# A change to a kernel

A Trainium2 kernel in Tile. Each change is traced through the code before it is run; then its result is given, and at the end why.

## The inputs

The reference program's inputs, by name, type and shape:

~~~text
r_user_embedding: float32 [1024, 128]
r_item_historical_embedding: float32 [1024, 100, 128]
r_item_embedding: float32 [1024, 128]
r_mask: int32 [1024, 100]
r_sequential_length: int32 [1024]
L0_rec_gru_Wih: float32 [384, 128]
L0_rec_gru_Whh: float32 [384, 128]
L0_rec_gru_bih: float32 [384]
L0_rec_gru_bhh: float32 [384]
L0_rec_att_W0: float32 [80, 512]
L0_rec_att_b0: float32 [80]
L0_rec_att_W1: float32 [40, 80]
L0_rec_att_b1: float32 [40]
L0_rec_att_W2: float32 [1, 40]
L0_rec_att_b2: float32 [1]
L0_rec_aug_Wr: float32 [128, 256]
L0_rec_aug_br: float32 [128]
L0_rec_aug_Wu: float32 [128, 256]
L0_rec_aug_bu: float32 [128]
L0_rec_aug_Wh: float32 [128, 256]
L0_rec_aug_bh: float32 [128]
L0_rec_ph_W0: float32 [200, 640]
L0_rec_ph_b0: float32 [200]
L0_rec_ph_W1: float32 [80, 200]
L0_rec_ph_b1: float32 [80]
L0_rec_ph_W2: float32 [1, 80]
L0_rec_ph_b2: float32 [1]
~~~

## The kernel

This version passes the check below. Parts that the changes do not touch are left out, as marked.

~~~python
from contextlib import ExitStack
import concourse.bass as bass
import concourse.tile as tile
from concourse import mybir
from concourse.bass import ts
from concourse.masks import make_identity
from concourse._compat import with_exitstack
F32 = mybir.dt.float32
BF16 = mybir.dt.bfloat16
I32 = mybir.dt.int32
U8 = mybir.dt.uint8
AF = mybir.ActivationFunctionType
ALU = mybir.AluOpType
AX = mybir.AxisListType
PSUM = bass.MemoryType.PSUM
DRAM = bass.MemoryType.DRAM
P = 128
B = 1024
T = 100
HB = 512
NH = B // HB
NG = B // P
GH = HB // P
R = 32
KH = HB // R
NK = B // R
A0, A1 = 80, 40
M0, M1 = 200, 80
MC = 100
QA, QB = (2, 3), (3, 2)
F1 = tuple(
    ((slice(R * a, R * a + R), slice(0, R)), (slice(R * b, R * b + A1 - R), slice(R, A1)))
    for a, b in zip(QA, QB)
)
SC = tuple(R * b + A1 - R for b in QB)
F0 = tuple(
    ((slice(0, 2 * R), slice(0, 2 * R)), (slice(s + 1, s + 1 + A0 - 2 * R), slice(2 * R, A0)))
    for s in SC
)
ENDS = (*range(8, 81, 8), 86, 90, 93, 96, 98, T)
G = 4
WHOLE = 1
READ = [G] * WHOLE + [2 * G] * ((T - WHOLE * G) // (2 * G))
READ += [T - sum(READ)] * (sum(READ) < T)
FIRST = [sum(READ[:q]) for q in range(len(READ))]
# ... lines 46 to 52 stand in the diff
    for lines in LINES
]
ALIVE = [[min(HB, 2 * -(-r // (2 * EIGHTH))) for r in room] for room in ROOM] + [[HB] * T]
WIDTHS = [[max(LEAST, n) for n in alive] for alive in ALIVE]
FREE_BANK, EARLY_BANKS, LATE_BANKS = 6, (2, 5, 6, 0), (3, 4, 1)
PR = P // NH
BQ = B // (P // R)
HALF_TIME = T // 2
@with_exitstack
def kernel_body(ctx: ExitStack, tc: tile.TileContext, a: dict, out: bass.AP):
    nc = tc.nc
    const = ctx.enter_context(tc.tile_pool(name="const", bufs=1))
    dram = ctx.enter_context(tc.tile_pool(name="dram", bufs=1, space=DRAM))
    keys_d = [
        dram.tile([B, n * P] if q < WHOLE else [NK * P, n * R], F32, name=f"keys_d{q}")
        for q, n in enumerate(READ)
    ]
    mask_d = dram.tile([T, B], BF16, name="mask_d")
# ... lines 71 to 77 stand in the diff
    def load(name, shape, src=None, dt=F32):
        t = const.tile(shape, dt, name=name)
        nc.sync.dma_start(out=t, in_=a[name] if src is None else src)
        return t
    ident = const.tile([P, P], F32, name="ident")
    item = const.tile([P, B], F32, name="item")
    hist = const.tile([P, B], F32, name="hist")
    pooled = const.tile([P, NK, R], F32, name="pooled")
    idx = const.tile([P, GH, NH * 2], I32, name="idx")
    idx_k = const.tile([P, KH, NH], I32, name="idx_k")
    idx_p = const.tile([P, HB // PR], I32, name="idx_p")
    h_all = const.tile([P, NH, HB], F32, name="h_all")
    h3 = [h_all[:, i, :] for i in range(NH)]
    mid = ctx.enter_context(tc.tile_pool(name="mid", bufs=2))
    kx = ctx.enter_context(tc.tile_pool(name="kx", bufs=NH))
    later = {}
    def gather(dst, src, g, i):
        nc.gpsimd.indirect_dma_start(
            out=dst,
            out_offset=None,
            in_=src,
            in_offset=bass.IndirectOffsetOnAxis(ap=idx[:, g, 2 * i : 2 * i + 1], axis=0),
        )
    rows = {}
    def load_rows(q, i, width, tiles):
        n = READ[q]
        if q < WHOLE:
            r = rows[q, i] = tiles.tile([P, GH, n * P], F32, tag="once", name="rows")
            for g in range(GH):
                gather(r[:, g, :], keys_d[q], g, i)
                yield
            return
        parts, tag = (2, "kt") if tiles is kx else (1, "rows")
        some = [
            tiles.tile([P, KH // parts, n * R], F32, tag=tag, name="rows") for _ in range(parts)
# ... lines 113 to 129 stand in the diff
    def gru_phase(pools):
        wih = const.tile([P, 3, P], F32, name="wih")
        nc.sync.dma_start(out=wih, in_=a["wih"])
        xp = pools.enter_context(tc.tile_pool(name="xp", bufs=8))
        x_first = xp.tile([P, HB], F32, name="x")
        nc.scalar.dma_start(out=x_first, in_=a["hist_x"][0][:, :HB])
        bih = load("bih", [P, 3])
        bhh = load("bhh", [P, 3])
        x_second = xp.tile([P, HB], F32, name="x")
        nc.scalar.dma_start(out=x_second, in_=a["hist_x"][0][:, HB:])
        whh = load("whh", [P, 3, P])
        nc.sync.dma_start(out=item, in_=a["item"])
        pre = pools.enter_context(tc.tile_pool(name="pre", bufs=1))
        brz = const.tile([P, 2], F32, name="brz")
        nc.gpsimd.memset(hist, 0.0)
        table = pre.tile([P, 1], F32, name="table")
        nc.scalar.activation(table, hist[:, 0:1], AF.Sigmoid)
        wk, wkq, wq, w12, bm = [], [], [], [], []
        for i in range(NH):
            for l, n in ((wk, "wk"), (wkq, "wkq"), (wq, "wq"), (w12, "w12_")):
                l.append(const.tile([P, P], F32, name=f"{n}{i}"))
                nc.gpsimd.memset(l[i], 0.0)
# ... lines 152 to 157 left out
        q0 = pre.tile([P, B], F32, name="q0")
        hp = pools.enter_context(tc.tile_pool(name="hp", bufs=5))
        wp = pools.enter_context(tc.tile_pool(name="wp", bufs=2))
        sp = pools.enter_context(tc.tile_pool(name="sp", bufs=2))
        kp = pools.enter_context(tc.tile_pool(name="kp", bufs=3 * NH))
        ps = pools.enter_context(tc.tile_pool(name="ps", bufs=6, space=PSUM))
        pa = pools.enter_context(tc.tile_pool(name="pa", bufs=2, space=PSUM))
        idle = wp.tile([P, HB], F32, tag="kq", name="idle", bufs=2 * NH)
        nc.vector.memset(idle, 0.0)
        for _ in range(2):
            p = pa.tile([P, HB], F32, tag="a", name="pd")
            for q in range(P // R):
                nc.tensor.matmul(
                    p[ts(q, R), :], lhsT=idle[:, ts(q, R)], rhs=idle, start=True, stop=True
# ... lines 172 to 188 left out
        def item_part():
            for i in range(NH):
                pq = ps.tile([P, HB], F32, tag="g", name="pq")
                nc.tensor.matmul(
                    pq, lhsT=wq[i], rhs=item[:, ts(i, HB)], start=True, stop=True
                )
                nc.scalar.activation(q0[:, ts(i, HB)], pq, AF.Identity, bias=bm[i])
        def load_later():
            once = dict(tag="once")
            mask_ti = mid.tile([T, B], I32, name="mask_ti", **once)
            nc.sync.dma_start(out=mask_ti, in_=a["mask_ti"])
            nc.sync.dma_start(
                out=early_d.rearrange("(p c) o -> p (c o)", p=P), in_=hist[:, : B // P]
            )
            yield
            mask_tb = mid.tile([T, B], BF16, name="mask_tb", **once)
            nc.scalar.copy(mask_tb, mask_ti)
            nc.sync.dma_start(out=mask_d, in_=mask_tb)
            yield
            on = pre.tile([P, NK, T], U8, name="on")
            later["on"] = on
            for i in reversed(range(NH)):
                mask_i = mid.tile([P, KH, T], I32, name="mask_i", **once)
                for p in range(0, P, R):
                    nc.sync.dma_start(
                        out=mask_i[p : p + R],
                        in_=a["mask"][ts(i, HB), :].rearrange("(k r) t -> r k t", r=R),
                    )
                yield
                nc.vector.tensor_scalar(
                    on[:, ts(i, KH), :], mask_i, 1.0, None, ALU.is_equal
# ... lines 220 to 227 left out
            for j, lines in enumerate(LINES):
                rooms.append(pre.tile([1, T], I32, name=f"room_i{j}"))
                ends = [t0 for t0, _, _ in lines[1:]] + [T]
                for (t0, n, fall), t1 in zip(lines, ends):
                    nc.gpsimd.iota(
                        rooms[-1][:, t0:t1],
                        pattern=[[-NH * fall, t1 - t0]],
                        base=NH * (EIGHTH * (HB + n) - fall * t0),
                        channel_multiplier=0,
                    )
            yield
            length = pre.tile([P, NG], F32, name="length")
            nc.scalar.copy(length, len_i)
            step = pre.tile([P, T], F32, name="step")
            nc.scalar.copy(step, step_i)
            own = pre.tile([P, NG], F32, name="own")
            nc.scalar.copy(own, ids[:, :, 0])
            room = []
            for j, room_i in enumerate(rooms):
                room.append(pre.tile([1, T], F32, name=f"room{j}"))
                nc.scalar.copy(room[-1], room_i)
            yield
# ... lines 250 to 261 left out
            len_r = mid.tile([P, B], I32, name="len_r", **once)
            nc.sync.dma_start(out=len_r, in_=a["len_i"].partition_broadcast(P))
            yield
# ... lines 265 to 284 left out
            yield
            order = mid.tile([P, B], F32, name="order", **once)
            nc.scalar.copy(order, len_r)
            yield
            row = mid.tile([P, B], F32, name="row", **once)
            nc.gpsimd.iota(
                row,
                pattern=[[1, B]],
# ... lines 293 to 296 left out
            yield
            nc.vector.scalar_tensor_tensor(
                out=order, in0=order, scalar=float(B), in1=row, op0=ALU.mult, op1=ALU.subtract
            )
            yield
# ... lines 302 to 311 left out
            yield
# ... lines 313 to 317 left out
            nc.vector.scalar_tensor_tensor(
                out=own, in0=length, scalar=float(B), in1=own, op0=ALU.mult, op1=ALU.subtract
            )
            yield
            rank = pre.tile([P, NG], F32, name="rank")
            rank_i = pre.tile([P, NG], I32, name="rank_i")
            for g in range(NG):
                above = mid.tile([P, B], F32, name="above", **once)
# ... lines 326 to 334 left out
                yield
            nc.vector.tensor_copy(rank_i, rank)
            for g in range(NG):
                nc.gpsimd.indirect_dma_start(
                    out=inv_d,
                    out_offset=bass.IndirectOffsetOnAxis(ap=rank_i[:, g : g + 1], axis=0),
                    in_=ids[:, g, :],
                    in_offset=None,
                )
                yield
            yield
# ... lines 346 to 348 left out
            for i in range(NH):
                nc.sync.dma_start(
                    out=idx_p[ts(i, PR), :].unsqueeze(2),
                    in_=inv_d.rearrange("(g r i) o -> i r g o", r=PR, i=NH)[i][:, :, 0:1],
                )
            place_i = pre.tile([P, KH, NH, 2], I32, name="place_i")
# ... lines 355 to 363 left out
            make_identity(nc, ident)
            yield
            nc.vector.tensor_scalar(idx_k, place_i[:, :, :, 1], quarter, None, ALU.add)
            last = pre.tile([P, NK], F32, name="last")
            nc.scalar.copy(last, len_k)
            column = pre.tile([P, R], F32, name="column")
            nc.vector.tensor_scalar(column, step[:, :R], quarter, None, ALU.add)
            yield
# ... lines 372 to 378 left out
            later["used"] = used
            yield
            for n, shape in (
                ("wr", [P, 2, P]),
                ("wu", [P, 2, P]),
# ... lines 384 to 392 left out
            ):
                later[n] = load(n, shape)
                if len(shape) > 2:
                    yield
            later["c2"] = load("c2", [P, 1], a["c2"].rearrange("a b -> (a b)").partition_broadcast(P))
        class Half:
            def __init__(self, i):
                self.i = i
                self.cols = ts(i, HB)
                self.ks = ts(i, KH)
                self.h = {}
                self.mv = self.copy = None
                self.first = {}
# ... lines 406 to 410 left out
            def load(self, t, again=False):
                if t or again:
                    x = xp.tile([P, HB], F32, name="x")
                    nc.sync.dma_start(out=x, in_=a["hist_x"][t][:, self.cols])
                    self.x[t] = x
            def load_mask(self, t):
                m = xp.tile([P, HB], BF16, name="m")
                nc.sync.dma_start(
                    out=m, in_=mask_d[t, self.cols].partition_broadcast(P)
                )
                self.m[t] = m
            def history(self, t):
                acc = hist[:, self.cols]
                x, m = self.x[t], self.m.pop(t)
                d = wp.tile([P, HB], F32, tag="kw", name="xm")
                nc.gpsimd.tensor_mul(d, x, m)
                nc.gpsimd.tensor_add(acc, acc, d)
            def gru(self, t, after_gate, after_sum):
                x = self.x[t]
                h = self.h[t - 1] if t else hist[:, self.cols]
                hn = hp.tile([P, HB], F32, tag="h", name="hn")
                self.h[t] = hn
                def gate(g, parts):
                    p = ps.tile([P, HB], F32, tag="g", name=f"ps{g}")
                    for j, (w, v) in enumerate(parts):
                        for q in range(P // R):
                            nc.tensor.matmul(
                                p[ts(q, R), :],
                                lhsT=w[:, g, ts(q, R)],
                                rhs=v,
                                start=(j == 0),
                                stop=(j == len(parts) - 1),
# ... lines 443 to 446 left out
                r = wp.tile([P, HB], F32, tag="r", name="r")
                nc.scalar.activation(r, pr, AF.Sigmoid, bias=brz[:, 0:1])
                after_gate()
                if t:
                    ph = gate(2, ((whh, h),))
                pi = gate(2, ((wih, x),))
                pz = gate(1, both)
                u = wp.tile([P, HB], F32, tag="u", name="u")
                if t:
                    nc.vector.scalar_tensor_tensor(
                        out=u,
                        in0=ph,
                        scalar=bhh[:, 2:3],
                        in1=r,
                        op0=ALU.add,
                        op1=ALU.mult,
                    )
                else:
                    nc.vector.tensor_scalar_mul(u, r, bhh[:, 2:3])
                nc.vector.tensor_add(pi, pi, u)
                nc.scalar.activation(pi, pi, AF.Tanh, bias=bih[:, 2:3])
                nc.scalar.activation(pz, pz, AF.Sigmoid, bias=brz[:, 1:2])
                after_sum()
                d = wp.tile([P, HB], F32, tag="d", name="d")
# ... lines 471 to 480 stand in the diff
                    self.copy = None
            def transpose(self, t):
                q, n = divmod(t, G)
                h = self.h.pop(t) if t < T - 1 else self.h[t]
                if n == 0:
                    self.kt[q] = (kx if q % 4 == 1 else kp).tile(
                        [P, KH, G, R], F32, tag="kt", name="kt"
                    )
                kt = self.kt[q]
                nc.vector.transpose(kt[:, :, n, :], h.rearrange("p (k r) -> p k r", r=R))
                if q < WHOLE:
                    to = keys_d[q][self.cols, :].rearrange(
                        "(k r) (n a c) -> n a r k c", r=R, n=G, c=R
                    )
                    for p in range(P // R):
                        nc.sync.dma_start(
                            out=to[n, p], in_=kt[p * R : (p + 1) * R, :, n, :]
                        )
                elif n == G - 1 and t < T - 1:
                    self.store(q)
            def store(self, q):
                row, part = divmod(q - WHOLE, 2)
                nc.sync.dma_start(
                    out=keys_d[WHOLE + row].rearrange("(k p) m -> p k m", p=P)[
                        :, self.ks, ts(part, G * R)
# ... lines 506 to 508 left out
            def pool(self, count, eng):
                while count and self.todo:
                    e, n, t = self.todo.pop(0)
                    count -= t is not None
                    acc = pooled[:, self.ks, :]
                    psum = eng is nc.vector and e[1] is not None
                    w = e[psum][:, self.ks, n].unsqueeze(2).to_broadcast(acc.shape)
                    if t is None:
                        eng.tensor_mul(acc, acc, w)
                        continue
                    k = self.kt[t // G][:, :, t % G, :]
                    if t == 0:
                        eng.tensor_mul(acc, k, w)
                    else:
                        if psum:
                            d = blocked(banks["kw"])
                        else:
                            d = wp.tile([P, KH, R], F32, tag="kw", name="kw")
                        eng.tensor_mul(d, k, w)
                        eng.tensor_add(acc, acc, d)
                    if t is not None and t % G == G - 1:
                        del self.kt[t // G]
            def load_features(self):
                self.rlen = xp.tile([P, HB], F32, tag="x", name="rlen")
                nc.sync.dma_start(
                    out=self.rlen,
                    in_=rlen_d.rearrange("g p -> (g p)")[self.cols].partition_broadcast(P),
                )
                self.user = xp.tile([P, HB], F32, tag="x", name="user")
                nc.sync.dma_start(out=self.user, in_=a["user"][:, self.cols])
            def cross_features(self):
                acc = hist[:, self.cols]
                nc.gpsimd.tensor_mul(acc, acc, self.rlen)
                self.cross = xp.tile([P, HB], F32, tag="x", name="cross")
                nc.gpsimd.tensor_mul(self.cross, item[:, self.cols], acc)
            def features(self, g):
                if g == 0:
                    self.part = kp.tile([P, GH, M0], F32, tag="kt", name="part")
                b = slice(self.i * HB + g * P, self.i * HB + (g + 1) * P)
                comb = (
                    self.user[:, ts(g, P)], item[:, b], hist[:, b], self.cross[:, ts(g, P)]
                )
                p = banks["f"][g % 2][:, :M0]
                for c, v in enumerate(comb):
                    nc.tensor.matmul(
                        p,
                        lhsT=v,
                        rhs=later["m0"][:, c, :],
# ... lines 557 to 559 left out
                yield
                nc.scalar.copy(self.part[:, g, :], p)
                if g == GH - 1:
                    nc.sync.dma_start(
                        out=part_d[self.cols, :].rearrange("(g p) f -> p g f", p=P),
                        in_=self.part,
                    )
                yield
        def blocked(t):
            return t.rearrange("p (k r) -> p k r", r=R)
        halves = [Half(i) for i in range(NH)]
        left = {}
        banks = {}
        def attend(t):
            p = left[t] = [pa.tile([P, HB], F32, tag="a", name="pm") for _ in halves]
            old = [half.mv if t else hist[:, half.cols] for half in halves]
            k_rows = slice(0 if t <= T else 2 * R, P)
            def pack(i, q, w, v, start, stop):
                s = ts(q, R)
                nc.tensor.matmul(p[i][s, :], lhsT=w[:, s], rhs=v, start=start, stop=stop)
            def first(i, q, j):
                if t < T:
                    w = (wk, wkq)[j][i]
                    pack(i, q, w, halves[i].first[t][j], j == 0 and q != QB[i], j == 1)
            def more(i, q):
                pack(i, q, w12[i][k_rows, :], old[i][k_rows, :], True, q == QA[i] or t >= T)
            for turn in range(2 * NH):
                i, j = divmod(turn, 2)
                for q in range(2):
                    first(i, q, j)
                if i == 0:
                    for q in range(2, P // R):
                        more((QA, QB)[j].index(q), q)
                else:
                    for q in range(2, P // R):
                        first(QB.index(q), q, j)
        blocks = [0, *ENDS]
        soft = {"stages": [], "exp": None, "j": 0}
        def take(t):
# ... lines 599 to 601 left out
            rows = slice(0 if t < T else 2 * R, P)
            sums = []
            for half in halves:
                if t < T:
                    sums.append(wp.tile([P, HB], F32, name="f"))
                    nc.vector.tensor_add(sums[-1], p[half.i], q0[:, half.cols])
            for half in halves:
                half.mv = wp.tile([P, HB], F32, name="mv", bufs=4)
                to, of, bias = half.mv[rows, :], p[half.i][rows, :], bm[half.i][rows, :]
                if t < T:
                    nc.scalar.activation(to, sums[half.i], AF.Relu)
                else:
                    nc.scalar.activation(to, of, AF.Relu, bias=bias)
# ... lines 615 to 617 left out
            for half in halves:
# ... lines 619 to 628 left out
        def softmax():
# ... lines 630 to 632 left out
            rows = n + (1 if j else 0)
            on = later["on"][:, :, b0:b1]
            top_old, den_old = soft.get("top"), soft.get("den")
            e = sp.tile([P, NK, 2 * G + 1], F32, name="e", bufs=3)
            both = e, None
            if banks:
                b = banks["e"].pop()
                both = e, b[:, : NK * (G + 1)].rearrange("p (k n) -> p k n", n=G + 1)
                e = both[1]
                top_n, den_n = (b[:, NK * m : NK * (m + 1)] for m in range(G + 1, G + 3))
            top = sp.tile([P, NK], F32, name="top", bufs=3)
            den = sp.tile([P, NK], F32, name="den", bufs=3)
            if both[1] is None:
                top_n, den_n = top, den
            soft.update(j=j + 1, top=top, den=den, e=both)
            def scores(i):
                ks = ts(i, KH)
                if banks:
                    pt = blocked(banks["pt"])
                else:
                    pt = pa.tile([P, KH, R], F32, tag="a", name="pt")
                nc.vector.transpose(
                    pt, s_bs[NH * (j % 2) + i].rearrange("p (k r) -> p k r", r=R)
                )
                nc.vector.tensor_mul(e[:, ks, :n], pt[:, :, :n], on[:, ks, :])
            def tops():
                scores(1)
                nc.vector.tensor_reduce(top_n, e[:, :, :n], AX.X, ALU.max)
                if j:
                    nc.vector.tensor_max(top, top_n, top_old)
                    nc.vector.tensor_sub(e[:, :, n], top_old, top_n)
                    if both[1] is not None:
# ... lines 665 to 669 left out
            def exponents():
                nc.scalar.activation(e[:, :, :rows], e[:, :, :rows], AF.Exp)
            def sums():
# ... lines 673 to 678 left out
                if last:
                    nc.vector.reciprocal(den, den)
                    nc.vector.tensor_mul(
                        e[:, :, :rows],
                        e[:, :, :rows],
                        den.unsqueeze(2).to_broadcast([P, NK, rows]),
                    )
                if both[1] is not None:
                    nc.vector.tensor_copy(both[0][:, :, :rows], e[:, :, :rows])
                for half in halves:
# ... lines 689 to 691 left out
            soft["stages"] += [lambda: scores(0), tops, sums]
# ... lines 693 to 696 left out
        def exponents():
            if soft["exp"] is not None:
# ... lines 699 to 704 left out
        more_early = load_rows(1, 0, HB, kx)
        def gather_early(n):
            for _ in range(n):
                next(more_early)
        late, again, early_from = 6, 24, 84
        for s in range(T):
            last = s == T - 1
            n, due = divmod(s - again, 4)
            n, i = divmod(n, NH)
            more_history = 0 <= n < late
            def loads():
                for half in halves:
# ... lines 717 to 723 left out
                if more_history and due == 0:
                    halves[i].load(n, again=True)
                    halves[i].load_mask(n)
            def after_gate():
                halves[1].keep()
# ... lines 729 to 732 left out
            for half in halves:
                half.gru(
                    s,
                    after_gate if half.i == 0 else halves[0].keep,
# ... lines 737 to 742 left out
            if s == 0:
                attention_weights()
            else:
                if not staged:
                    next(rest, None)
                if s == 1:
                    item_part()
                attend(s - 1)
            for n_x in range(s + (s > early_from), min(s + (s >= early_from), T - 1) + 1):
                for half in halves:
                    if n_x >= late:
                        half.history(n_x)
            for half in halves:
                if last:
                    half.cross_features()
            if s == T - 2:
                gather_early(4)
            for half in halves:
                half.pool(2 if len(half.todo) > 7 or s >= 92 else 1, nc.gpsimd)
                if s >= GATHER:
                    next(early[half.i], None)
            if more_history and due == 2:
# ... lines 765 to 787 stand in the diff
        n = ENDS[-3] - ENDS[-4] + 1
        copy = banks["e"][0][:, : NK * n].rearrange("p (k n) -> p k n", n=n)
        nc.vector.tensor_copy(copy, weights[:, :, :n])
        for half in halves:
            half.todo = [
                ((w[0], copy if w[0] is weights else None), n, t) for w, n, t in half.todo
            ]
        halves[0].pool(T, nc.gpsimd)
# ... lines 796 to 830 stand in the diff
        fp = pools.enter_context(tc.tile_pool(name="fp3", bufs=NH))
# ... lines 832 to 837 stand in the diff
        ]
        pa = pools.enter_context(tc.tile_pool(name="pa3", bufs=1, space=PSUM))
        wr, wu, wh = later["wr"], later["wu"], later["wh"]
# ... lines 841 to 849 stand in the diff
                ring.append(n)
            return ps[n].tile([P, HB], F32, tag="g", name=name)
        def first_step(i):
            k = keys.pop((0, i))
            gates = []
            for j, (n, f) in enumerate((("u", AF.Sigmoid), ("h", AF.Tanh))):
                if j:
                    p = pa.tile([P, HB], F32, tag="a", name=f"p{n}")
                else:
                    p = bank(f"p{n}", FREE_BANK)
                nc.tensor.matmul(p, lhsT=later["w" + n][:, 1, :], rhs=k, start=True, stop=True)
                gate = fp.tile([P, HB], F32, name=f"first_{n}")
                nc.scalar.activation(gate, p, f, bias=later["b" + n])
                gates.append(gate)
            return gates
# ... lines 865 to 872 stand in the diff
                    p[:, ts(g, P)],
                    lhsT=sorted_rows[i][:, g, t : t + 1].to_broadcast([P, P]),
                    rhs=ident,
                    start=True,
                    stop=True,
                )
        def first_state(i, p):
            weight_row(0, i, p)
            u, h = gates[i]
            nc.vector.tensor_mul(p, p, u)
            nc.vector.tensor_mul(h3[i], p, h)
        def first_weights(i, p):
# ... lines 885 to 897 stand in the diff
                at = att.pop((t, 0))
            else:
                at = wp.tile([P, HB], F32, name="at", bufs=6)
            att[t, i] = at
            if t >= one:
                at = at[:, ts(i, P)]
            nc.sync.dma_start(
                out=at[:, :w], in_=att_d[i][t, :w].partition_broadcast(P)
            )
        def load_key(t, i, n=None):
            q = max(j for j, first in enumerate(FIRST) if first <= t)
            w, m, r = widths[t], t - FIRST[q], rows[q, i]
            if t >= one and i:
                k = keys.pop((t, 0))
            else:
                k = qp.tile([P, HB], F32, name="k3")
            keys[t, i] = k
            if t >= one:
                k = k[:, ts(i, P)]
            if q < WHOLE:
                p = pa.tile([P, HB], F32, tag="a", name="pk3") if n is None else bank("pk3", n)
                for g in range(-(-w // P)):
                    nc.tensor.transpose(p[:, ts(g, P)], r[:, g, ts(m, P)], ident)
                nc.scalar.copy(k[:, :w], p[:, :w])
            else:
                w, n = -(-w // R), KH // len(r)
                for j, part in enumerate(r):
                    u = min(w - j * n, n)
                    if u > 0:
                        nc.vector.transpose(
                            k.rearrange("p (k r) -> p k r", r=R)[:, j * n : j * n + u, :],
                            part[:, :u, ts(m, R)],
                        )
        def open_gates(t, i, banks=(None,) * 3):
            k = keys.pop((t, i))[:, : widths[t]]
            for m, name, n in zip((wr, wh, wu), ("pr", "ph", "pu"), banks):
                p = opened[t, i, name] = bank(name, n)[:, : widths[t]]
# ... lines 935 to 939 left out
        def open_state(t, i):
            r, u, rest = resets.pop((t, i))
            ph = close_gate(t, i, "ph", wh, r)
            c = wp.tile([P, HB], F32, name="c3")[:, : widths[t]]
            nc.scalar.activation(c, ph, AF.Tanh, bias=later["bh"])
            states[i] = u, c, rest, h3[i][:, : widths[t]]
        def half_step(t, i):
            w, h = widths[t], h3[i][:, : widths[t]]
            before, after = ((t - 1, 1), (t, 1)) if i == 0 else ((t, 0), (t + 1, 0))
            if before in resets:
                open_state(*before)
            pr = close_gate(t, i, "pr", wr, h)
            pu = close_gate(t, i, "pu", wu, h)
            nc.scalar.activation(pr, pr, AF.Sigmoid, bias=later["br"])
            nc.scalar.activation(pu, pu, AF.Sigmoid, bias=later["bu"])
            state = states.pop(1 - i, None)
            if state is not None:
                nc.vector.tensor_mul(state[0], state[0], state[1])
            r = wp.tile([P, HB], F32, name="r3")[:, :w]
            nc.vector.tensor_mul(r, h, pr)
            if state is not None:
                nc.vector.tensor_sub(state[3], state[0], state[2])
            if t == 1 and i == 0:
                store_weights(0, pa.tile([P, HB], F32, tag="a", name="pw"))
# ... lines 964 to 966 left out
            nc.vector.tensor_mul(pu, pu, att.pop((t, i))[:, :w])
            rest = wp.tile([P, HB], F32, name="rest")[:, :w]
# ... lines 969 to 971 left out
            later["pace"] = rest[:, 0:1]
            resets[t, i] = r, pu, rest
            if after[0] < min(T, one) and (*after, "pr") not in opened:
                open_gates(*after)
            elif after[0] == one < T:
                open_both(one, "pr", "pu", "ph")
            if t == 1 and i:
                store_weights(1, spare)
            if t + 2 < T:
                load_att(t + 2, i)
            if t == FIRST[1] - 1:
                load_key(t + 1, i)
            if FIRST[1] - 2 < t < T - 2:
# ... lines 985 to 988 left out
        def open_both(t, *names):
            w = widths[t]
            for name in names:
                p = opened[t, name] = bank(name)
                m = {"pr": wr, "ph": wh, "pu": wu}[name]
# ... lines 994 to 997 left out
        def add_both(t, name, m, v, stop):
            w = widths[t]
# ... lines 1000 to 1002 left out
        def whole_step(t):
            w = widths[t]
            h = h_all[:, :, :w]
            last = sums.pop(t - 1, None)
            if last is None:
                add_both(t, "pr", wr[:, 0, :], h, True)
                add_both(t, "pu", wu[:, 0, :], h, True)
            else:
                c, rest, old = last
                add_both(t, "pr", wr[:, 0, :], c, True)
                add_both(t, "pu", wu[:, 0, :], c, True)
                nc.vector.tensor_sub(old, c, rest)
            pr, pu = (both(opened.pop((t, name)), w) for name in ("pr", "pu"))
            nc.scalar.activation(pr, pr, AF.Sigmoid, bias=later["br"])
            nc.scalar.activation(pu, pu, AF.Sigmoid, bias=later["bu"])
# ... lines 1018 to 1021 left out
            tile = wp.tile([P, HB], F32, name="r3")
            r = both(tile, w)
            nc.vector.tensor_mul(r, h, pr)
            nc.vector.tensor_mul(pu, pu, both(att.pop((t, 1)), w, P))
            later["pace"] = tile[:, 0:1]
            rest = both(wp.tile([P, HB], F32, name="rest"), w)
# ... lines 1028 to 1031 left out
            c = both(wp.tile([P, HB], F32, name="c3"), w)
            nc.scalar.activation(
                c, both(opened.pop((t, "ph")), w), AF.Tanh, bias=later["bh"]
            )
            if t + 1 < T:
                open_both(t + 1, "ph")
                add_both(t + 1, "pr", minus[0], rest, False)
                add_both(t + 1, "pu", minus[1], rest, False)
            if t + 2 < T:
                load_key(t + 2, 1)
                for i in range(NH):
                    load_att(t + 2, i)
            nc.vector.tensor_mul(c, pu, c)
            sums[t] = c, rest, h
        def last_state(i):
            u, c, rest, h = states.pop(i)
            nc.vector.tensor_mul(u, u, c)
            nc.vector.tensor_sub(h, u, rest)
        def predict(g, last=False):
            m0, m1 = later["m0"], later["m1"]
            n = M0 // MC
            tag = "last" if last else "a"
            def of_pool(name):
                return bank(name) if last else pa.tile([P, HB], F32, tag="a", name=name)
            def rows_of(out_ap, in_ap, o, i):
                nc.gpsimd.indirect_dma_start(
                    out=out_ap,
                    out_offset=o and bass.IndirectOffsetOnAxis(ap=idx_p[:, g : g + 1], axis=0),
                    in_=in_ap,
                    in_offset=i and bass.IndirectOffsetOnAxis(ap=idx_p[:, g : g + 1], axis=0),
                )
            part = sp.tile([P, M0], F32, tag=f"part_{tag}", name="part3")
            rows_of(part, part_d, None, True)
            yield
            f0 = sp.tile([MC, n, P], F32, name="f0")
            p0 = [of_pool("p0") for _ in range(n if last else 1)]
            p0 = [p0[j if last else 0][:MC, ts(0 if last else j, P)] for j in range(n)]
            def of_part(j):
                nc.tensor.matmul(
                    p0[j], lhsT=part[:, ts(j, MC)], rhs=ident, start=True, stop=False
                )
            def of_state(j, i):
                nc.tensor.matmul(
                    p0[j][:, ts(i, PR)],
                    lhsT=m0[:, 4, ts(j, MC)],
                    rhs=h3[i][:, ts(g, PR)],
# ... lines 1078 to 1080 left out
            if last and one < T:
                for j in range(n):
                    of_part(j)
                yield
                for j in range(n):
                    nc.tensor.matmul(
                        p0[j].rearrange("p (i r) -> p i r", i=NH),
                        lhsT=m0[:, 4, ts(j, MC)],
                        rhs=h_all[:, :, ts(g, PR)],
# ... lines 1090 to 1092 left out
                yield
            elif last:
                for j in range(n):
                    of_part(j)
                for i in range(NH):
                    for j in range(n):
                        of_state(j, i)
                    yield
            else:
# ... lines 1102 to 1105 left out
                yield
            for j in range(n):
                nc.scalar.activation(
                    f0[:, j, :], p0[j], AF.Sigmoid, bias=later["c0"][:, j : j + 1]
                )
            yield
# ... lines 1112 to 1116 left out
            yield
            f1 = sp.tile([M1, P], F32, name="f1")
            nc.scalar.activation(f1, p1, AF.Sigmoid, bias=later["c1"])
            yield
            p2 = of_pool("p2")[:, 0:1]
            nc.tensor.matmul(p2, lhsT=f1, rhs=later["m2"], start=True, stop=True)
            yield
            y = sp.tile([P, 1], F32, name="y")
            nc.scalar.activation(y, p2, AF.Sigmoid, bias=later["c2"])
# ... lines 1126 to 1129 left out
            for q in range(P // R):
                nc.tensor.matmul(
                    p[ts(q, R), :],
                    lhsT=y.to_broadcast([P, R]),
                    rhs=later["places"][q // 2][:, ts(q % 2, BQ)],
# ... lines 1135 to 1137 left out
            all_y = later["all_y"]
# ... lines 1139 to 1143 left out
        def last_places():
            own = sp.tile([P, 1], F32, name="own3", bufs=1)
            nc.gpsimd.tensor_copy(own, idx_p[:, 0:1])
            later["places"] = []
            for i in range(NH):
                row = wp.tile([P, HB], F32, tag="att_r", name="places", bufs=2)
# ... lines 1150 to 1156 left out
                nc.gpsimd.tensor_scalar(row, row, own, None, ALU.is_equal)
                later["places"].append(row)
        def earlier_results():
            later["all_y"] = wp.tile([P, BQ], F32, tag="att_t", name="all_y", bufs=2)
            nc.sync.dma_start(
                out=later["all_y"],
                in_=early_d.rearrange("(q c) o -> q (o c)", c=BQ)
                .unsqueeze(1)
                .to_broadcast([P // R, R, BQ]),
            )
        def gathers(q):
            for i in range(NH):
                yield from load_rows(q, i, widths[FIRST[q]], kp)
        def spread(q):
            ahead = 3 if widths[FIRST[q]] > HB // 2 else 4
            n = NH * -(-widths[FIRST[q]] // R)
            return spread_over(n, NH * (FIRST[q] - FIRST[q - 1] + 1 - ahead))
        def spread_over(n, slots):
            done = [-(-j * n // slots) for j in range(slots + 1)]
            return [b - a for a, b in zip(done, done[1:])]
        for i in range(NH):
            load_key(0, i, (None, FREE_BANK)[i])
# ... lines 1179 to 1187 stand in the diff
        open_gates(1, 0, LATE_BANKS)
        for i in range(NH):
            load_key(3, i)
        spare = bank("spare", EARLY_BANKS[-1])
        first_state(0, pa.tile([P, HB], F32, tag="a", name="first"))
# ... lines 1193 to 1206 stand in the diff
                elif i == 0:
# ... lines 1208 to 1213 stand in the diff
                        jobs.remove(job)
            left = alive[t + 1] if t + 1 < T else 0
            for g in range(1, HB // PR):
                if left <= g * PR < alive[t]:
                    jobs.append([0, predict(g)])
# ... lines 1219 to 1230 stand in the diff
        if one < T:
            next(final)
            c, rest, h = sums.pop(T - 1)
            nc.vector.tensor_sub(h, c, rest)
        else:
            open_state(T - 1, 1)
            next(final)
            last_state(1)
        all_of(final)
    with ExitStack() as pools, tc.manual_schedule():
        gru_phase(pools)
    def augru(n):
        with ExitStack() as pools, tc.manual_schedule():
            augru_phase(pools, WIDTHS[n], ALIVE[n])
    over = nc.values_load(over_d, min_val=0, max_val=len(LINES))
    with tc.If(over > 0) as many:
        with tc.If(over < 2) as fits:
            augru(1)
        with fits.Else():
            augru(2)
    with many.Else():
        augru(0)
def _laid_out(np, r):
# ... lines 1254 to 1258 left out
    d = {
# ... lines 1260 to 1275 left out
        "wr": blocks(w["aug_Wr"], 2),
        "wu": blocks(w["aug_Wu"], 2),
# ... lines 1278 to 1289 left out
def kernel(**inputs):
# ... lines 1291 to 1303 left out
    out = nc.dram_tensor("out_0", (B,), F32, kind="ExternalOutput").ap()
# ... lines 1305 to 1308 left out
~~~

## The check

Each version is built for the chip and then run in the instruction-level simulator with its race detector on. The run must end, and the outputs must be finite and agree with the reference within bounds. A version can fail by a data race, a semaphore race, a deadlock, NaN or inf, wrong values, a read of memory that it has not written, or a refusal by the build. The simulator fills memory that was never written with NaN and refuses most reads of bytes that still belong to an earlier tile. Tile gives a tile its slot at its first write; tiles of one tag take their slots in the order in which the code first writes them, while other ready work may be reordered; a deadlock over slots is found when the kernel is built. The race detector takes semaphore waits and drains, with what follows from them, as order. Queue order serves between TensorE's matmuls and transposes, except in the row-tile case below; on another engine it does not order a compute instruction's write after an earlier compute instruction's read, whatever the distance. It also counts as data races, when nothing orders them, two engines on one PSUM bank and 32-partition quadrant, reads included; two matmuls from different row tiles of one tiling mode into one bank and quadrant; and two Pool instructions in which different Q7 cores both read or both write the same 16 partitions, the cores being counted from each operand's start partition. A wait on an engine's compute instruction covers its earlier compute instructions. Most reads of SBUF or PSUM bytes last written under another tensor's name are refused, padding included.

## Change 1, to the kernel above

~~~diff
--- before.py
+++ after.py
@@ -46,7 +46,7 @@
 AHEAD = 2
 GATHER = 70
 EIGHTH, LEAST = 8, R
-ONE = 96
+ONE = 72
 LINES = (((0, 2, 38), (16, 8, 41)), ((0, 40, 41),))
 ROOM = [
     [max((t0, EIGHTH * (HB + n) - fall * t) for t0, n, fall in lines if t0 <= t)[1] for t in range(T)]
@@ -71,7 +71,9 @@
     inv_d = dram.tile([B, 2], I32, name="inv_d")
     over_d = dram.tile([1, 1], I32, name="over_d")
     att_d = [dram.tile([T, HB], F32, name=f"att_d{i}") for i in range(NH)]
-    pooled_d = dram.tile([B, P], F32, name="pooled_d")
+    pooled_d = [
+        dram.tile([B, n], F32, name=f"pooled_d{j}") for j, n in enumerate((R, P - R))
+    ]
     rlen_d = dram.tile([NG, P], F32, name="rlen_d")
     part_d = dram.tile([B, M0], F32, name="part_d")
     early_d = dram.tile([B, 1], F32, name="early_d")
@@ -113,17 +115,20 @@
         ]
         rows[q, i] = some
         for k in range(-(-width // R)):
-            part, at = divmod(k, KH // parts)
-            r = some[part]
-            if later.get("pace") is not None:
-                nc.gpsimd.tensor_copy(r[:, at, 0:1], later["pace"])
-            nc.gpsimd.indirect_dma_start(
-                out=r[:, at, :],
-                out_offset=None,
-                in_=keys_d[q],
-                in_offset=bass.IndirectOffsetOnAxis(ap=idx_k[:, k, i : i + 1], axis=0),
-            )
-            yield
+            load_row(q, i, k)
+            yield
+    def load_row(q, i, k):
+        some = rows[q, i]
+        part, at = divmod(k, KH // len(some))
+        r = some[part]
+        if later.get("pace") is not None:
+            nc.gpsimd.tensor_copy(r[:, at, 0:1], later["pace"])
+        nc.gpsimd.indirect_dma_start(
+            out=r[:, at, :],
+            out_offset=None,
+            in_=keys_d[q],
+            in_offset=bass.IndirectOffsetOnAxis(ap=idx_k[:, k, i : i + 1], axis=0),
+        )
     def all_of(steps):
         for _ in steps:
             pass
@@ -471,10 +476,12 @@
                 nc.vector.tensor_sub(d, h, pi)
                 nc.vector.tensor_mul(d, pz, d)
                 nc.vector.tensor_add(pi, pi, d)
+                self.copy = hn, pi
+                if t == T - 1 and self.i:
+                    self.keep()
                 kq = wp.tile([P, HB], F32, tag="kq", name="kq", bufs=2 * NH)
                 nc.vector.tensor_mul(kq, pi, item[:, self.cols])
                 self.first[t] = hn, kq
-                self.copy = hn, pi
             def keep(self):
                 if self.copy is not None:
                     nc.scalar.copy(*self.copy)
@@ -765,23 +772,24 @@
                 halves[i].history(n)
         all_of(rest)
         b = [ps.tile([P, HB], F32, tag="g", name="last") for _ in range(6)]
-        banks.update(e=[b[0], b[1]], kw=b[3], pt=b[2], f=[b[4], b[5]])
+        banks.update(e=[b[0], b[5]], kw=b[4], pt=b[3], f=[b[1], b[2]])
         features = [half.features(g) for half in halves for g in range(GH)]
         def some(*these):
             for f in these:
                 next(features[f])
         gather_early(4)
-        halves[1].keep()
+        some(0, 1)
         take(T - 2)
         attend(T - 1)
         stage(2)
         weights = soft["e"][0]
         exponents()
         some(0, 1)
+        some(2, 3)
         take(T - 1)
-        some(0, 1)
+        some(2, 3)
         attend(T)
-        some(2)
+        some(4)
         for half in halves:
             half.transpose(T - 1)
         stage()
@@ -796,35 +804,38 @@
         halves[1].pool(1, nc.vector)
         stage()
         take(T)
-        some(2)
+        some(4)
         attend(T + 1)
-        some(3, 4)
+        some(5, 6)
         stage()
         take(T + 1)
         exponents()
-        some(3, 4)
         some(5, 6)
+        some(7)
         for half in halves:
             half.store((T - 1) // G)
         halves[1].pool(T, nc.vector)
         stage()
         gather_early(3)
         halves[0].pool(T, nc.gpsimd)
-        some(5, 6)
         some(7)
         stage(2)
         exponents()
-        some(7)
         stage()
         halves[0].pool(T, nc.gpsimd)
         halves[1].pool(T, nc.vector)
-        all_of(more_early)
+        gather_early(3)
         for half in reversed(halves):
             t = blocked(s_bs[NH * (soft["j"] % 2) + half.i])
             nc.vector.tensor_mul(t, later["used"][:, half.ks, :], pooled[:, half.ks, :])
-            to = pooled_d[half.cols, :].rearrange("(k r) (p c) -> p r k c", r=R, c=R)
-            later["att", half.i] = [(to[p], t[p * R : (p + 1) * R]) for p in range(P // R)]
-        for to, t in later["att", 1] + later["att", 0][G - 1 :]:
+            first, others = (
+                d[half.cols, :].rearrange("(k r) (p c) -> p r k c", r=R, c=R) for d in pooled_d
+            )
+            nc.sync.dma_start(out=first[0], in_=t[:R])
+            later["att", half.i] = [
+                (others[p - 1], t[p * R : (p + 1) * R]) for p in range(1, P // R)
+            ]
+        for to, t in later["att", 1]:
             nc.sync.dma_start(out=to, in_=t)
     def augru_phase(pools, widths, alive):
         qp = pools.enter_context(tc.tile_pool(name="qp3", bufs=4 * NH))
@@ -832,6 +843,9 @@
         wp = pools.enter_context(tc.tile_pool(name="wp3", bufs=3))
         sp = pools.enter_context(tc.tile_pool(name="sp3", bufs=2))
         kp = pools.enter_context(tc.tile_pool(name="kp3", bufs=4))
+        minus = [wp.tile([P, P], F32, name=f"minus{j}", bufs=1) for j in range(2)]
+        one = min((t for t in range(T) if widths[t] <= ONE), default=T)
+        sums = {}
         ps = [
             pools.enter_context(tc.tile_pool(name=f"ps3_{n}", bufs=1, space=PSUM))
             for n in range(7)
@@ -841,9 +855,6 @@
         keys, att, opened, resets, states = {}, {}, {}, {}, {}
         later["pace"] = None
         ring = [*LATE_BANKS, *EARLY_BANKS]
-        minus = [wp.tile([P, P], F32, name=f"minus{j}", bufs=1) for j in range(2)]
-        one = min((t for t in range(T) if widths[t] <= ONE), default=T)
-        sums = {}
         def bank(name, n=None):
             if n is None:
                 n = ring.pop(0)
@@ -865,8 +876,15 @@
         def gather_weights(i):
             r = wp.tile([P, GH, P], F32, tag="att_r", name="att_r", bufs=2)
             for g in range(GH):
-                gather(r[:, g, :], pooled_d, g, i)
+                gather(r[:, g, :R], pooled_d[0], g, i)
             return r
+        def gather_more():
+            for i in range(NH):
+                for g in range(GH):
+                    r = sorted_rows[i][:, g, R:]
+                    nc.gpsimd.tensor_copy(r[:, 0:1], later["pace"])
+                    gather(r, pooled_d[1], g, i)
+                    yield
         def weight_row(t, i, p):
             for g in range(GH):
                 nc.tensor.matmul(
@@ -885,13 +903,15 @@
             weight_row(1, i, p)
             at = att[1, i] = wp.tile([P, HB], F32, name="at", bufs=6)
             nc.scalar.copy(at, p)
-        def store_weights(i, p):
+        def store_weights(i, p, t0=0, t1=R):
+            n = t1 - t0
             for g in range(GH):
-                nc.tensor.transpose(p[:, ts(g, P)], sorted_rows[i][:, g, :], ident)
+                nc.tensor.transpose(p[:n, ts(g, P)], sorted_rows[i][:, g, t0:t1], ident)
             rows_t = wp.tile([P, HB], F32, tag="att_t", name="att_t", bufs=2)
-            nc.vector.tensor_copy(rows_t, p)
-            nc.sync.dma_start(out=att_d[i], in_=rows_t[:T, :])
-            load_att(2, i)
+            nc.vector.tensor_copy(rows_t[:n, :], p[:n, :])
+            nc.sync.dma_start(out=att_d[i][t0:t1], in_=rows_t[:n, :])
+            if t0 == 0:
+                load_att(2, i)
         def load_att(t, i):
             w = widths[t]
             if t >= one and i:
@@ -1179,9 +1199,11 @@
         gates = [first_step(i) for i in range(NH)]
         for i in range(NH):
             load_key(1, i, (FREE_BANK, None)[i])
-        for to, t in later["att", 0][: G - 1]:
+        for to, t in later["att", 0]:
             nc.scalar.dma_start(out=to, in_=t)
         sorted_rows = [gather_weights(i) for i in range(NH)]
+        for k in range(14, KH):
+            load_row(1, 0, k)
         for i in range(NH):
             load_key(2, i, (FREE_BANK, None)[i])
         open_gates(1, 1, EARLY_BANKS)
@@ -1193,14 +1215,15 @@
         first_weights(0, spare)
         ahead = load_rows(1, 1, widths[FIRST[1]], kp)
         due = spread_over(-(-widths[FIRST[1]] // R), NH * (FIRST[1] - 2))
+        more = gather_more()
         jobs, final = [], None
         for t in range(1, T):
+            if t == one:
+                open_state(t - 1, 1)
+                last_state(1)
             if t + 1 in FIRST[1:-1]:
                 all_of(ahead)
                 ahead, due = gathers(FIRST.index(t + 1) + 1), spread(FIRST.index(t + 1) + 1)
-            if t == one:
-                open_state(t - 1, 1)
-                last_state(1)
             for i in range(NH):
                 if t < one:
                     half_step(t, i)
@@ -1208,6 +1231,10 @@
                     whole_step(t)
                 for _ in range(due.pop(0) if due else 0):
                     next(ahead, None)
+                if t > FIRST[1]:
+                    next(more, None)
+                if t == FIRST[2]:
+                    store_weights(i, pa.tile([P, HB], F32, tag="a", name="pw"), R, T)
                 for n, job in enumerate(list(jobs)):
                     job[0] += 1
                     if n == 0 and job[0] > 2 * G and next(job[1], job) is job:
@@ -1219,12 +1246,12 @@
                     if left:
                         next(jobs[-1][1])
             if t == T - G:
+                for m, to in zip((wr, wu), minus):
+                    nc.gpsimd.tensor_scalar_mul(to, m[:, 0, :], -1.0)
                 final = predict(0, last=True)
                 next(final)
             if t == HALF_TIME:
                 last_places()
-                for m, to in zip((wr, wu), minus):
-                    nc.gpsimd.tensor_scalar_mul(to, m[:, 0, :], -1.0)
         for _, job in jobs:
             all_of(job)
         earlier_results()
~~~

### Trace

1. The diff, hunk by hunk.
- `ONE = 96` becomes 72. It sets `one`, the step where `whole_step` takes over.
- `pooled_d` splits into DRAM tiles [1024, 32] and [1024, 96].
- `load_rows` hands its body to `load_row(q, i, k)`.
- `self.copy` is set before `kq`; half 1 calls `keep()` at t = 99, and the later `halves[1].keep()` goes.
- `banks` reassigns b[1] to b[5], and the `some(...)` calls are reordered.
- `all_of(more_early)` becomes `gather_early(3)`; pooled rows are stored to two tensors, half 0 later from the scalar queue.
- `minus`, `one`, `sums` are created earlier in `augru_phase`.
- `gather_weights` fetches 32 columns; `gather_more` fetches the other 96; `store_weights` takes `t0, t1`.
- `load_row(1, 0, k)` runs for k in 14..15.
- `open_state`/`last_state` at `t == one` move ahead of the gather switch; `more` is stepped; a second `store_weights` comes at `FIRST[2]`.
- The multiplies that write `minus` move from `t == HALF_TIME` to `t == T - G`.

2. `ONE`. For `augru(0)` the lines are `((0, 2, 38), (16, 8, 41))`. From t = 16 the room is 8·520 − 41t = 4160 − 41t, and alive is 2·ceil(room/16). A width of at most 72 needs room ≤ 576, so 41t ≥ 3584. At t = 87 the room is 593, giving 76; at t = 88 it is 552, giving 70. Hence `one` = 88. With 96 it was 83 (room 757, width 96). For `augru(1)`, 4416 − 41t ≤ 576 first holds at t = 94 (562, width 72). For `augru(2)` all widths are 512 and `one` = 100. A width of 70 fits `ts(i, P)` blocks of 128 columns, so the smaller limit itself harms nothing.

3. Split of `pooled_d`. Does each block of 32 columns land where it is read? `first[0]` is the sole p block of the 32-wide tensor and takes `t[:R]`. For p = 1..3, `others[p - 1]` takes `t[p*32:(p+1)*32]`, covering columns 0..95 of the second tensor. Half 1's others go on sync in the first phase, half 0's on scalar in the second. Both come before any trip of `gather_more`. Every column has a writer.

4. `load_row` and the early gathers. `HB` = 512 gives 16 steps. `gather_early` is called with 4 at s = 98, then 4, 3, 3, that is 14 steps: k = 0..13. The added loop issues k = 14 and 15. With `KH // len(some)` = 8, these are rows 6 and 7 of the second part. `later["pace"]` is None at that point, set so at the top of `augru_phase`. The first use of `rows[1, 0]` is `load_key(4, 0)`, and `if t == FIRST[1] - 1:` puts that at t = 3. Sixteen of sixteen rows exist by then.

5. `keep` and banks. `self.copy = hn, pi` is set after `tensor_add(pi, pi, d)`, so `keep` copies the finished state; `kq` only reads `pi`. The removed call would have done the same copy later. Bank roles: e is b[0], b[5]; kw is b[4]; pt is b[3]; f is b[1], b[2]. Six banks, no repetition. Do the features get two `next` calls each? 0 and 1: twice. 2 and 3: twice. 4: twice. 5 and 6: twice. 7: twice. Those sharing a bank (0 and 2, 1 and 3, 4 and 6, 5 and 7) are copied before the next is begun: `some(0, 1)` closes before `some(2, 3)`; `some(5, 6)` closes before the second call of 7, but 7's first call follows the closing of 5 in program order. That closes.

6. `gather_weights`, `gather_more`, `store_weights`. `weight_row` reads columns 0 and 1, inside the 32 gathered. At t = 1 `store_weights(0, ...)` transposes [128, 32] into `p[:32, ...]`, copies 32 rows and stores `att_d[i][0:32]`. `READ` is 4 followed by twelve 8s, so `FIRST` is 0, 4, 12, and so on. `if t > FIRST[1]: next(more, None)` begins at t = 5, two a step, so eight gathers finish at t = 8. At t = 12 rows 32..99 are transposed: n = 68, from columns 32..99, all gathered (32..127). `load_att(t + 2, i)` first needs row 32 at t = 30. The `att_r` slots pass to `places` at t = 50, after their last read at t = 12. The pace copy writes column 32 through Pool, SBUF to SBUF, legal, and is overwritten by the gather.

7. Moved `open_state(t - 1, 1)` and `last_state(1)`. The states come from t = 87, whose half steps are done. The gather code between touches `rows` and `ahead` only. At `one` = 88, `t + 1` = 89 is not in `FIRST`, whose late members are 76, 84, 92. Nothing is taken away.

8. `minus`. Its writes are now
`if t == T - G:` / `nc.gpsimd.tensor_scalar_mul(to, m[:, 0, :], -1.0)`,
that is, at t = 96, after both trips of the `for i` loop. Its reads are in `whole_step`:
`add_both(t + 1, "pr", minus[0], rest, False)` and the same with `minus[1]`, whenever `t + 1 < T`.
Is any `whole_step` issued before t = 96? `if t < one: half_step ... ` gives way to `whole_step(t)` at t = 88 in `augru(0)`. The calls at t = 88, 89, ..., 95, and the one at 96 itself, precede the write in the code. That is nine steps with reads of `minus` before its first write. In `augru(1)` t = 94, 95 and 96 do so; in `augru(2)` no reads occur.

9. Could another line fill `minus` first? The tiles are made by `wp.tile([P, P], F32, name=f"minus{j}", bufs=1)`, which writes nothing; moving this line earlier does not change that. The removed lines under `HALF_TIME` wrote at t = 50, well ahead of 83. The unprinted body of `add_both` receives `m` as the matmul weight; its call passes `wr[:, 0, :]` in the same position, so it is an operand being read. The parts left out that lie in `whole_step` and `add_both` are short and used for gates; no printed line writes `minus` earlier. Could Tile move the later write forward? Dependencies follow code order, so a later write is ordered after the earlier read, not before it.

10. What happens at the read? The bytes of `minus[0]` have had no writer under that name. They hold the fill value or what an earlier tile left, both refused by the check. This is met on every schedule on branch `augru(0)`, and on `augru(1)`. An alternative is that the builder objects because the tile has no slot at the read, since a slot is given at first write; the printed lines do not settle that. NaN in the gates would be the consequence rather than the first sign.

11. Weighing. The pooled split, the gather counts, the features and the moved state close. The move of the `minus` multiplies to t = 96 assumes that `whole_step` starts no earlier, whereas the computed `one` is 88 or 94. The forecast is a failure by reading never-written memory, with a refusal by the build as a second possibility.

Verdict before the run: it reads memory that it has not written, or goes out of bounds (chance of passing: 3 in 100).

### Result

The version read memory that it had not written, or went out of bounds.

~~~text
RuntimeError: Attempt to read data for sbuf tensor minus0_27382 (id: 4518) accessed memory that's potentially conflicting with
  - table_120 (line 150, id: 21)
  - q0_150 (line 163, id: 36)
~~~

## Trying a fix

Steps 8 to 10 found it. The refused `minus0_27382` (id 4518) is `minus[0]`, read by `whole_step` before the write at `t == T - G`. Its bytes still belong to the first phase's `table_120` (id 21) and `q0_150` (id 36). The write must precede `one`, so it returns to `HALF_TIME`.

~~~diff
--- before.py
+++ after.py
@@ -1247,10 +1247,10 @@
                         next(jobs[-1][1])
             if t == T - G:
-                for m, to in zip((wr, wu), minus):
-                    nc.gpsimd.tensor_scalar_mul(to, m[:, 0, :], -1.0)
                 final = predict(0, last=True)
                 next(final)
             if t == HALF_TIME:
                 last_places()
+                for m, to in zip((wr, wu), minus):
+                    nc.gpsimd.tensor_scalar_mul(to, m[:, 0, :], -1.0)
         for _, job in jobs:
             all_of(job)
~~~

Both tiles are written at t = 50, before the first `whole_step` at t = 88 or 94, and `wr` and `wu` are loaded by then. The multiplies stand where the passing kernel had them, so they add no tile or slot. The remaining risk is a fault the refusal hid, in the split gathers, the bank roles or the earlier `keep`. The trace closes those, so a pass is likely. Chance of passing: 88 in 100.

The patched version passed the check.

The run confirms that filling `minus` at `HALF_TIME` ends the refused read; the patched version was not run on a chip. It cures the fault, and gives up only the later place of the two multiplies. "The write must precede `one`" is too strict: it has to precede the first `add_both` with `minus[0]`, inside `whole_step(one)`. The message does not name the reader. The gathers and bank roles passed together, so no hunk is proven alone.

## Why change 1 failed

The deciding rule is the check's: most reads of bytes last written under another tensor's name are refused, the read of `minus[0]` here among them. `wp.tile(...)` writes nothing, so it gives `minus` no content. Before the change the multiplies under `if t == HALF_TIME:` ran at t = 50, ahead of every `one`, and that protected the reads.

By the code a chip would be harmed too (not run): leftover bytes would serve as gate weights in place of the negated `wr` and `wu`.

The trace in hindsight. Step 8 decided it: `one` = 88 or 94 against a write at 96, nine or three steps of reads; both counts hold on recounting.

Step 7 is false in "touches `rows` and `ahead` only": the block also assigns `due`, by `ahead, due = gathers(...), spread(...)`. Its finding stands, since neither 89 nor 95 is in `FIRST`.

Three smaller slips decide nothing. Step 1 says that half 0 is stored later from the scalar queue, but its first block, `first[0]`, goes out on the sync queue in the first phase. Step 5 lists the features that share a bank in pairs, but by `banks["f"][g % 2]` features 0, 2, 4 and 6 share one bank and 1, 3, 5 and 7 the other; the pairs 2 and 4, and 3 and 5, are closed in order too. Step 11 says that the move assumes that `whole_step` starts no earlier than t = 96, but a start at 96 would also read first, since the write follows that call.

Step 9 partly guessed at omitted lines of `whole_step` and `add_both` ("short and used for gates"). The message, a refused read of `minus0`, agrees with treating `minus` as an operand read there.

The result settles the doubt in steps 10 and 11 over a refusal by the build: the failure was the read itself.

To carry over. When a change moves the code that fills a tile to a later place, find the first read of the tile in every branch, here from `ONE` and the widths, and check that the write precedes that read in code order.
